# A change to a kernel

A Trainium2 kernel in raw Bass. Each change is traced through the code before it is run; then its result is given, and at the end why.

## The inputs

From the reference program:

~~~python
kernel_name = 'mk_xattn_seq_d4_seqx_r8_4c3444'
~~~

The reference program's inputs, by name, type and shape:

~~~text
x: float32 [8, 128, 256]
ctx_2048: float32 [8, 128, 256]
mask_BxS2_ik0: int32 [8, 128]
mask_BxS2_bf1: bool [8, 128]
mask_Bx1x2048_bf1: bool [8, 1, 256]
L0_xattn_Wqkv0: float32 [3072, 128]
L0_xattn_Wqkv1: float32 [3072, 128]
L0_xattn_Winj0: float32 [3072, 128]
L0_xattn_Winj1: float32 [3072, 128]
L0_xattn_Wo: float32 [128, 1024]
L0_xattn_bo: float32 [128]
L0_xattn_r_w_bias: float32 [16, 64]
L1_xattn_q_w: float32 [256, 256]
L1_xattn_q_b: float32 [256]
L1_xattn_kv_w: float32 [256, 512]
L1_xattn_kv_b: float32 [512]
L1_xattn_out_w: float32 [256, 256]
L1_xattn_out_b: float32 [256]
L1_xattn_postnorm_w: float32 [256]
L1_xattn_mlp_w1: float32 [256, 1024]
L1_xattn_mlp_b1: float32 [1024]
L1_xattn_mlp_w2: float32 [1024, 256]
L1_xattn_mlp_b2: float32 [256]
L2_xattn_ln1_w: float32 [256]
L2_xattn_ln1_b: float32 [256]
L2_xattn_q_w: float32 [256, 256]
L2_xattn_q_b: float32 [256]
L2_xattn_k_w: float32 [256, 256]
L2_xattn_k_b: float32 [256]
L2_xattn_v_w: float32 [256, 256]
L2_xattn_v_b: float32 [256]
L2_xattn_cproj_w: float32 [256, 256]
L2_xattn_cproj_b: float32 [256]
L2_xattn_ln2_w: float32 [256]
L2_xattn_ln2_b: float32 [256]
L2_xattn_fc_w: float32 [256, 1024]
L2_xattn_fc_b: float32 [1024]
L2_xattn_proj_w: float32 [1024, 256]
L2_xattn_proj_b: float32 [256]
L3_xattn_Wq: float32 [128, 128]
L3_xattn_bq: float32 [128]
L3_xattn_Wk: float32 [128, 128]
L3_xattn_bk: float32 [128]
L3_xattn_Wv: float32 [128, 128]
L3_xattn_bv: float32 [128]
~~~

## The kernel

This version passes the check below. Parts that the changes do not touch are left out, as marked.

~~~python
from contextlib import ExitStack
import concourse.bass as bass
from concourse import mybir
from concourse.alu_op_type import AluOpType as ALU
F32 = mybir.dt.float32
BF16 = mybir.dt.bfloat16
I32 = mybir.dt.int32
U8 = mybir.dt.uint8
ACT = mybir.ActivationFunctionType
AX_X = mybir.AxisListType.X
P = 128
B = 8
D = 256
NH = 16
HG = 4
NG = NH // HG
NQKV = 3 * NH * 64
NEG = -(2.0 ** 100)
# ... lines 19 to 21 left out
for _name, _n in (("bo", 1), ("rwb", 8), ("qb1", 2), ("kb1", 2), ("b1", 8), ("qb2", 2), ("kb2", 2),
                  ("fcb", 8), ("bq", 1), ("bk", 1)):
# ... lines 24 to 26 left out
for _name, _n in (("vb1", D), ("ob1", D), ("pw", D), ("b2", D), ("ln1w", D), ("ln1b", D), ("vb2", D),
                  ("cb", D), ("ln2w", D), ("ln2b", D), ("pb", D), ("bv", P)):
    ROWS[_name] = (sum(n for _, n in ROWS.values()), _n)
NROWS = sum(n for _, n in ROWS.values())
# ... lines 31 to 50 stand in the diff
         "q3": ("Qx", 8, 8)}
TAKEN.update({u: ({"q": "Q0", "k": "K0", "v": "V0"}[u[0]], 4, int(u[-1]) + 1) for u in PROJ})
def build(nc, z_in, ctxT_in, ctx_in, mask1, mask2, mask3, w0, wo, w1qk, w1v, w1o, w1a, w1b,
          w2qkv, w2o, w2a, w2b, w3, cols_in, rows_in, ident_in, hmask_in, sel_in, out):
    with ExitStack() as stack:
        def sb(name, shape, dt=F32):
            return stack.enter_context(nc.sbuf_tensor(name, shape, dt))
# ... lines 58 to 61 left out
        MX = [ps(f"MX{i}") for i in range(2)]
        SC = [ps(f"SC{i}") for i in range(2)]
        PV = [ps(f"PV{i}") for i in range(2)]
        GP = [ps(f"GP{i}") for i in range(2)]
        W0 = sb("W0", [P, 6, 4, 512])
        WO = sb("WO", [P, 8, P])
        W1QK = sb("W1QK", [P, 2, 2, D])
        W1V = sb("W1V", [P, 2, D])
        W1O = sb("W1O", [P, NG, D])
        W2QKV = sb("W2QKV", [P, 3, 2, D])
        W2O = sb("W2O", [P, NG, D])
        WA = sb("WA", [P, 2, 1024])
        WB = sb("WB", [P, 8, D])
        W3 = sb("W3", [P, 3, P])
        cols = sb("cols", [P, NCOLS])
        rows = sb("rows", [P, NROWS])
        ident = sb("ident", [P, P])
        identb = sb("identb", [P, P], BF16)
# ... lines 80 to 86 stand in the diff
        Q12 = work[:, 0:NH * P].rearrange("p (h l) -> p h l", l=P)
        Q3 = work[:].rearrange("p (h l) -> p h l", l=D)
        X, T, G = (work[:, 1024 * i:1024 * i + 1024] for i in range(3))
# ... lines 90 to 92 left out
        uC = sb("uC", [P, D])
        hT = sb("hT", [P, 2, D])
        Q0 = sb("Q0", [P, NH, D])
        K0 = sb("K0", [P, 8, D])
        K0b = sb("K0b", [P, 2, 2, D], BF16)
        Qb = sb("Qb", [P, 2, HG, D], BF16)
        V0 = sb("V0", [P, 2, 1024])
        Pr = sb("Pr", [P, 4, 512])
        Psum = sb("Psum", [P, 2, 512])
        mx = sb("mx", [P, 2, 2, HG])
# ... lines 103 to 110 stand in the diff
        K2 = sb("K2", [P, 2, P])
        K2b = sb("K2b", [P, 2, P], BF16)
        V2 = sb("V2", [P, NH, 32])
# ... lines 114 to 120 stand in the diff
        xa = sb("xa", [P, D])
        xb = sb("xb", [P, D])
        oT = sb("oT", [P, 2, P])
        x1 = sb("x1", [P, D])
        x3 = x1
# ... lines 126 to 134 stand in the diff
        m2col = sb("m2col", [P, 1], U8)
        m3row = sb("m3row", [P, D], U8)
        m3col = sb("m3col", [P, 2], U8)
        b1row = sb("b1row", [P, D], BF16)
        b2row = sb("b2row", [P, P], BF16)
        b3row = sb("b3row", [P, D], BF16)
        bcol = sb("bcol", [P, 5])
# ... lines 142 to 146 left out
        scratch = nc.dram_tensor("scratch", [P, NG, D], F32, kind="Internal").ap()
        def col(name, i=0):
            return cols[:, COLS[name][0] + i:COLS[name][0] + i + 1]
        def colrange(name, a, b):
            return cols[:, COLS[name][0] + a:COLS[name][0] + b]
        def row(name):
            return rows[:, ROWS[name][0]:ROWS[name][0] + ROWS[name][1]]
        ld_w0 = [sem(f"ld_w0_{i}") for i in range(6)]
        ld_proj, ld_par, ld_rows, ld_wo, ld_w1, ld_w2, ld_w3, ld_mlp, ld_ctx, ld_res, ld_msk, ld_c3, st_u3, st_out = (
            sem(n) for n in ("ld_proj", "ld_par", "ld_rows", "ld_wo", "ld_w1", "ld_w2", "ld_w3", "ld_mlp", "ld_ctx",
                             "ld_res", "ld_msk", "ld_c3", "st_u3", "st_out"))
        const_p, const_v = sem("const_p"), sem("const_v")
        mx_full = [sem(f"mx_full{i}") for i in range(2)]
        gp_full = [sem(f"gp_full{i}") for i in range(2)]
# ... lines 161 to 169 stand in the diff
                                    "G", "x1", "x3"))
        (s_msk, s_xm, s_nst, s_ninv, s_xn, s_v, s_std, s_o3) = (
            sem("s_" + n) for n in ("msk", "xm", "nst", "ninv", "xn", "v", "std", "o3"))
        v_step, p_step, f_step, v_apart, p_apart = (
            sem(n) for n in ("v_step", "p_step", "f_step", "v_apart", "p_apart"))
# ... lines 175 to 178 left out
        class Order:
            def __init__(self, names, base, b):
                self.names, self.base, self.b = names, base, b
            def at(self, name):
                n = self.names.index(name)
                return n % 2, self.base + n // 2
            def bank_taken(self, name):
# ... lines 186 to 188 left out
                if n < 0:
                    name, k = (PROJ[n], 0) if is_first(self.b) else (BODY[n], self.b - 1)
                else:
                    name = self.names[n]
# ... lines 193 to 199 stand in the diff
            return Order(LAST if is_last(b) else BODY, b * (len(BODY) // 2) + len(PROJ) // 2, b)
        prologue = Order(PROJ, 0, None)
        def mx_bank_taken(b, n):
            L, g, u = MX_UNITS[n - 2]
            k = b - 1 if n < 2 else b
            if u == "T":
# ... lines 206 to 215 stand in the diff
            eng.wait_ge(s, value)
        class Apart:
            def __init__(self, eng, scratch, s, per_batch):
                self.eng, self.scratch, self.s, self.per_batch = eng, scratch, s, per_batch
            def begin(self, b):
                self.b, self.n = b, 0
            def wait(self, *waits):
                for s, v in waits:
                    wait(self.eng, s, v)
                wait(self.eng, self.s, self.b * self.per_batch + self.n)
                self.eng.tensor_tensor(self.scratch, half[:], half[:], ALU.add).then_inc(self.s, 1)
                self.n += 1
            def end(self):
                assert self.n == self.per_batch, self.n
        class Chain:
            def __init__(self, eng, s, per_batch):
                self.eng, self.s, self.per_batch = eng, s, per_batch
            def begin(self, b):
                self.b, self.n = b, 0
            def step(self, instruction, apart=None):
                instruction.then_inc(self.s, 1)
                self.n += 1
                if apart is not None:
                    apart.wait((self.s, self.b * self.per_batch + self.n))
                else:
                    self.eng.wait_ge(self.s, self.b * self.per_batch + self.n)
# ... lines 242 to 248 left out
        def order_of_maxima(L):
            steps = STEPS[L]
            before = [[] for _ in range(NG * steps + 1)]
            for _, g, u in (unit for unit in MX_UNITS if unit[0] == L):
                at = g * steps - 1 if u == "T" else g * steps + u - steps - 1
                before[max(at, -1)].append((g, u))
            return before
        def every_batch(eng, body):
            body(0)
# ... lines 258 to 263 stand in the diff
            def load_mlp(a, c):
                sp.dma_start(WA[:], a).then_inc(ld_mlp, 16)
                sp.dma_start(WB[:], c).then_inc(ld_mlp, 16)
            sp.dma_start(zP[:], z_in[0]).then_inc(ld_proj, 16)
            sp.dma_start(uP[:], ctx_in[0]).then_inc(ld_proj, 16)
            for i in range(6):
                sp.dma_start(W0[:, i], w0[i]).then_inc(ld_w0[i], 16)
                if i == 0:
                    sp.dma_start(cols[:], cols_in).then_inc(ld_par, 16)
                    sp.dma_start(ident[:], ident_in).then_inc(ld_par, 16)
                    sp.dma_start(hmask[:], hmask_in).then_inc(ld_par, 16)
                    sp.dma_start(sel32, sel_in).then_inc(ld_par, 16)
            sp.dma_start(WO[:], wo).then_inc(ld_wo, 16)
            sp.dma_start(rows[:], rows_in.to_broadcast([P, NROWS])).then_inc(ld_rows, 16)
            for dst, src in ((W1QK, w1qk), (W1V, w1v), (W1O, w1o)):
                sp.dma_start(dst[:], src).then_inc(ld_w1, 16)
            load_mlp(w1a, w1b)
            for dst, src in ((W2QKV, w2qkv), (W2O, w2o)):
                sp.dma_start(dst[:], src).then_inc(ld_w2, 16)
# ... lines 283 to 323 left out
        def _(pe):
# ... lines 325 to 348 left out
            def attention(b, o, L, K, Kb, Qf, V, mrow, ready, between=None):
# ... lines 350 to 377 left out
                def shift_rows(g):
                    n = MX_UNITS.index((L, g, "T"))
                    rows_out = MX[n % 2][:].bitcast(BF16)
                    wait(pe, *mx_bank_taken(b, n))
                    pe.wait_ge(nm_ready, 16 * b + 4 * L + g + 1)
                    for s in range(halves):
                        mm = pe.transpose(rows_out[0:8, s * P:s * P + P], nm[:, g % 2, s, :], identb[:])
                    mm.then_inc(mx_full[n % 2], 1)
                def scores(g, u):
                    n = SC_BASE[L] + g * steps + u
                    heads, kc, w = unit_heads(L, g, u)
                    wait(pe, p_ready, SC_N * b + n - 1)
                    if u == 0:
                        pe.wait_ge(nmT_ready, 16 * b + 4 * L + g + 1)
                    for j, h in enumerate(heads):
                        dst = SC[n % 2][:, j * w:j * w + w]
                        pe.matmul(dst, sel[:, h % HG, :], nmT[:, g % 2, 0:w], start=True, stop=False,
                                  skip_group_check=True)
                        mm = pe.matmul(dst, K(h)[:, kc * P:kc * P + P], Qf(h), start=False, stop=True,
                                       skip_group_check=True)
                    mm.then_inc(sc_full, 1)
# ... lines 399 to 414 stand in the diff
                def denominator(c):
                    pe.wait_ge(ps_ready, 8 * b + c + 1)
                    for j in range(2):
                        mm = pe.matmul(PV[c % 2][64 * j:64 * j + 64, D:2 * D], ones[:],
                                       Psum[:, c % 2, j * D:j * D + D], start=True, stop=True,
                                       skip_group_check=True)
                    mm.then_inc(den_done, 1)
                def out_chunk(c):
                    bank, n = o.at("wo")
                    if c == 0:
                        pe.wait_ge(*o.bank_taken("wo"))
                        pe.wait_ge(ld_wo, 16)
                    pe.wait_ge(s_A0, 8 * b + c + 1)
                    mm = pe.matmul(GP[bank][:, 0:D], WO[:, c, :], A0[:, c, :], start=(c == 0), stop=(c == 7),
                                   skip_group_check=True)
                    if c == 7:
                        mm.then_inc(gp_full[bank], 1)
# ... lines 432 to 458 left out
            def body(b):
                o = order_of(b)
                def fill(*names):
                    if not is_last(b):
                        for name in names:
                            project(name, o, b + 1)
                def begin(name, *ready):
                    bank, n = o.at(name)
                    pe.wait_ge(*o.bank_taken(name))
                    for s, v in ready:
                        pe.wait_ge(s, v)
                    return GP[bank], gp_full[bank]
                def transpose_pair(name, src, ready):
                    g, full = begin(name, ready)
                    for c in range(2):
                        mm = pe.transpose(g[:, c * P:c * P + P], src[:, c * P:c * P + P], ident[:])
                    mm.then_inc(full, 1)
                def heads_T(name, W, rhs, width, *ready):
                    g, full = begin(name, *ready)
                    for m in range(2):
                        for c in range(2):
                            mm = pe.matmul(g[:, m * width:m * width + width], W[:, c, m * P:m * P + P], rhs(c),
                                           start=(c == 0), stop=(c == 1), skip_group_check=True)
                    mm.then_inc(full, 1)
# ... lines 483 to 490 stand in the diff
                    g, full = begin(name, *ready)
                    for j in range(4):
                        f = 4 * int(name[1]) + j
                        for c in range(2):
                            mm = pe.matmul(g[:, j * P:j * P + P], WA[:, c, f * P:f * P + P], oT[:, c, :],
                                           start=(c == 0), stop=(c == 1), skip_group_check=True)
                    mm.then_inc(full, 1)
                def mlp_out(name, which):
                    g, full = begin(name)
                    for f in range(8):
                        if f % 4 == 0:
                            pe.wait_ge(s_G, 4 * b + 2 * which + f // 4 + 1)
                        mm = pe.matmul(g[:, 0:D], G[:, f * P:f * P + P], WB[:, f, :], start=(f == 0), stop=(f == 7))
                    mm.then_inc(full, 1)
# ... lines 505 to 552 stand in the diff
                                   start=True, stop=True, skip_group_check=True)
                mm.then_inc(full, 1)
# ... lines 555 to 560 stand in the diff
            pe.wait_ge(const_p, 1)
            pe.wait_ge(ld_par, 64)
            for name in PROJ:
# ... lines 564 to 566 left out
        def _(act):
            def take(o, name):
                bank, n = o.at(name)
                act.wait_ge(gp_full[bank], n + 1)
                return GP[bank]
            def project(name, o):
                g = take(o, name)
                i = int(name[-1])
                if name[0] == "k":
                    act.activation(K0[:, 2 * i:2 * i + 2, :].rearrange("p c l -> p (c l)"), g[:], ACT.Copy)\
                        .then_inc(s_K0, 1)
# ... lines 578 to 580 left out
            def attention(b, L, scale, middle=None, bank_done=None):
# ... lines 582 to 640 left out
            def mlp(b, which, between):
                for i in range(2):
                    h = slice(512 * i, 512 * i + 512)
                    act.wait_ge(s_X, 4 * b + 2 * which + i + 1)
                    act.activation(T[:, h], X[:, h], ACT.Square).then_inc(s_sq, 1)
                between()
                for i in range(2):
                    h = slice(512 * i, 512 * i + 512)
                    act.wait_ge(s_T, 4 * b + 2 * which + i + 1)
                    act.activation(T[:, h], T[:, h], ACT.Tanh, scale=GELU_C).then_inc(s_th, 1)
            def body(b):
                o = order_of(b)
                def fill(*names):
                    if not is_last(b):
                        for name in names:
                            project(name, o)
                def turned(name, dst, s):
                    g = take(o, name)
                    act.activation(dst, g[:, 0:D].rearrange("p (c k) -> p c k", c=2), ACT.Copy).then_inc(s, 1)
                def keys(name, K, Kb, bias, width, s):
                    g = take(o, name)
                    n = width and len(bias)
                    for m in range(n):
                        for dst in (K, Kb):
# ... lines 665 to 696 stand in the diff
                        act.activation(junk, src[:], func, accum_out=stat[:, 4 + i:5 + i]).then_inc(s_nst, 1)
                        act.wait_ge(s_nst, 3 * b + i + 1)
                def sums(i):
                    act.wait_ge(pv_done, SC_N * b + SC_BASE[3] + 8 * i + 8)
                    wait(act, st_u3, 16 * b)
                    act.activation(U3[:, 2 * i:2 * i + 2, :].rearrange("p g i -> p (g i)"), PV[(PV_BASE[3] + i) % 2][:],
                                   ACT.Copy).then_inc(s_U3, 1)
# ... lines 704 to 706 left out
            act.wait_ge(const_p, 1)
            act.wait_ge(ld_par, 64)
            for name in PROJ[4:]:
                project(name, prologue)
            every_batch(act, body)
            std3(B - 1)
        @block.vector
# ... lines 714 to 720 stand in the diff
                return GP[bank]
            def project(name, o):
                g = take(o, name)
                i = int(name[-1])
                for r in range(2):
                    p = slice(64 * r, 64 * r + 64)
                    bias = colrange("rwb", 2 * i, 2 * i + 2)[p].unsqueeze(2).to_broadcast([64, 2, D])
                    ins = dve.tensor_tensor(Q0[p, 4 * i + r:4 * i + r + 3:2, :],
                                            g[p, :].rearrange("p (c l) -> p c l", c=2), bias, ALU.add)
                ins.then_inc(s_Q0, 1)
            def attention(b, L, after_step=None):
                steps = STEPS[L]
                halves = 2 if L in (0, 3) else 1
                def maxima(g, u):
                    n = MX_UNITS.index((L, g, u))
                    dve.wait_ge(mx_full[n % 2], b * (MX_N // 2) + n // 2 + 1)
                    if halves == 2:
                        dst, a = mx[:, g % 2, :, u], 2
                    else:
                        a = HG // steps
                        dst = mx[:, g % 2, 0, a * u:a * u + a]
                    dve.tensor_reduce(dst, MX[n % 2][:].rearrange("p (a k) -> p a k", a=a), AX_X, ALU.max,
                                      negate=True).then_inc(mx_done, 1)
                def split(g):
                    m, hi, lo = mx[:, g % 2, 0:halves], nm[:, g % 2, 0:halves, 0:4], nm[:, g % 2, 0:halves, 4:8]
                    dve.wait_ge(mx_done, SC_N * b + SC_BASE[L] + (g + 1) * steps)
                    chain.step(dve.tensor_copy(hi, m))
                    dve.tensor_tensor(lo, m, hi, ALU.subtract).then_inc(nm_ready, 1)
                def maxima_before(n):
                    for g, u in order_of_maxima(L)[n]:
                        if u != "T":
                            maxima(g, u)
                        if u == steps - 1:
                            split(g)
                maxima_before(-1)
                for n in range(NG * steps):
                    maxima_before(n)
                    if after_step:
# ... lines 759 to 776 stand in the diff
                    dve.scalar_tensor_tensor(
                        out=Q12[:, 8 * i:8 * i + 8, :], in0=g[:, i * P:i * P + P].unsqueeze(1).to_broadcast([P, 8, P]),
                        scalar=col(bias, i), in1=hmask[:, 0:8].unsqueeze(2).to_broadcast([P, 8, P]),
                        op0=ALU.add, op1=ALU.mult).then_inc(s_Qx, 1)
            def block3(b, o, i):
                g = take(o, "q3")
                at = HG * (i % 3)
                if i == 3:
                    dve.wait_ge(sc_full, SC_N * b + SC_BASE[3] + 4)
                dve.scalar_tensor_tensor(
                    out=Q3[:, at:at + HG, :], in0=g[:, 0:D].unsqueeze(1).to_broadcast([P, HG, D]),
                    scalar=col("bq"), in1=hmask[:, 8 + HG * i:8 + HG * i + HG].unsqueeze(2).to_broadcast([P, HG, D]),
                    op0=ALU.add, op1=ALU.mult).then_inc(s_Qx, 1)
            def mlp(b, o, names, bias, which):
                for i, name in enumerate(names):
                    g = take(o, name)
                    h = slice(512 * i, 512 * i + 512)
                    dve.tensor_tensor(X[:, h].rearrange("p (f k) -> p f k", k=P),
                                      g[:].rearrange("p (f k) -> p f k", k=P),
                                      colrange(bias, 4 * i, 4 * i + 4).unsqueeze(2).to_broadcast([P, 4, P]),
                                      ALU.add).then_inc(s_X, 1)
                for i in range(2):
                    h = slice(512 * i, 512 * i + 512)
                    dve.wait_ge(s_sq, 4 * b + 2 * which + i + 1)
                    chain.step(dve.tensor_scalar(T[:, h], T[:, h], GELU_A, 1.0, ALU.mult, ALU.add))
                    dve.tensor_tensor(T[:, h], T[:, h], X[:, h], ALU.mult).then_inc(s_T, 1)
                for i in range(2):
                    h = slice(512 * i, 512 * i + 512)
                    dve.wait_ge(s_th, 4 * b + 2 * which + i + 1)
                    dve.scalar_tensor_tensor(out=G[:, h], in0=T[:, h], scalar=1.0, in1=X[:, h], op0=ALU.add,
                                             op1=ALU.mult).then_inc(s_G, 1)
# ... lines 808 to 825 left out
            def output3(b):
# ... lines 827 to 830 left out
                dve.tensor_tensor(C3[:, 3, :], C3[:, 3, :], m3[:], ALU.mult).then_inc(s_o3, 1)
                ending.end()
            def body(b):
# ... lines 834 to 836 left out
                def fill(*names):
                    if not is_last(b):
                        for name in names:
                            project(name, o)
                def steps0(n):
                    if n == 4:
                        wait(dve, st_u3, 16 * b)
                    if n >= 4 and n % 2 == 0:
                        quotient0(b, (n - 4) // 2)
                    if n == 9 and not is_first(b):
# ... lines 847 to 874 stand in the diff
                dve.wait_ge(s_ssq, b + 1)
                dve.tensor_scalar(stat[:, 1:2], stat[:, 0:1], 1.0 / D, 1e-6, ALU.mult, ALU.add).then_inc(s_var, 1)
                dve.wait_ge(s_pow, 3 * b + 1)
                dve.wait_ge(s_xa, 2 * b + 1)
                dve.scalar_tensor_tensor(out=xb[:], in0=xa[:], scalar=stat[:, 2:3], in1=row("pw"), op0=ALU.mult,
                                         op1=ALU.mult).then_inc(s_xb, 1)
                mlp(b, o, ("m0", "m1"), "b1", 0)
                g = take(o, "w2")
                dve.wait_ge(s_res2, 2 * b + 1)
                dve.scalar_tensor_tensor(out=x1[:], in0=g[:, 0:D], scalar=0.5, in1=res2[:], op0=ALU.mult,
                                         op1=ALU.add).then_inc(s_x1, 1)
                layer_norm(b, x1, (s_x1, b + 1), "ln1w", "ln1b", 2)
                blocks12(o, "q2", "qb2")
# ... lines 888 to 895 stand in the diff
                layer_norm(b, xa, (s_xa, 2 * b + 2), "ln2w", "ln2b", 3)
                mlp(b, o, ("n0", "n1"), "fcb", 1)
                g = take(o, "v3")
                dve.tensor_tensor(V3[:, :, :, 0:8], g[:, 0:D].rearrange("p (c h d) -> p c h d", c=2, d=8),
                                  row("bv").rearrange("p (h d) -> p h d", d=8).unsqueeze(1)
                                  .to_broadcast([P, 2, NH, 8]), ALU.add).then_inc(s_v3, 1)
                g = take(o, "w4")
                dve.wait_ge(s_res2, 2 * b + 2)
                dve.scalar_tensor_tensor(out=x3[:], in0=g[:, 0:D], scalar=0.5, in1=res2[:], op0=ALU.mult,
                                         op1=ALU.add).then_inc(s_x3, 1)
                for i in range(3):
                    block3(b, o, i)
                def steps3(n):
                    if n == 3:
                        block3(b, o, 3)
                    if n == 14:
                        dve.wait_ge(s_nst, 3 * b + 3)
                        dve.reciprocal(stat[:, 7:8], stat[:, 6:7]).then_inc(s_ninv, 1)
                attention(b, 3, steps3)
                chain.end()
                apart.end()
            dve.memset(Q0[:], 0.0)
# ... lines 918 to 924 stand in the diff
            dve.wait_ge(const_v, 1)
            for name in PROJ[:4]:
# ... lines 927 to 929 left out
            end3(B - 1)
            output3(B - 1)
# ... lines 932 to 957 stand in the diff
                power(b, 1)
                power(b, 2)
                pool.wait_ge(s_x1, b + 1)
                pool.tensor_tensor(res1[:], x1[:], row("cb"), ALU.add).then_inc(s_res1, 1)
                power(b, 3)
                pool.tensor_tensor(res2[:], xa[:], row("pb"), ALU.add).then_inc(s_res2, 1)
                pool.wait_ge(s_x3, b + 1)
                pool.wait_ge(s_msk, N_MSK * (b + 1))
                pool.tensor_tensor(xm[:], x3[:], m3[:], ALU.mult).then_inc(s_xm, 1)
# ... lines 967 to 972 left out
                chain.step(pool.tensor_tensor(stat3[:, 1:2], stat3[:, 1:2], half[:], ALU.pow), apart)
                chain.step(pool.tensor_scalar(xn[:], xm[:], stat3[:, 0:1], stat3[:, 1:2], ALU.subtract, ALU.mult))
                pool.tensor_tensor(xn[:], xn[:], m3[:], ALU.mult).then_inc(s_xn, 1)
                chain.end()
                apart.end()
            pool.memset(b1row[:], 0.0)
            pool.memset(b2row[:], 0.0)
# ... lines 980 to 987 stand in the diff
def launch_constants(np):
    ident = np.eye(P, dtype=np.float32)
# ... lines 990 to 1020 left out
    ident, hmask, sel = launch_constants(np)
# ... lines 1022 to 1046 left out
~~~

## The check

Each version is built for the chip and then run in the instruction-level simulator with its race detector on. The run must end, and the outputs must be finite and agree with the reference within bounds. A version can fail by a data race, a semaphore race, a deadlock, NaN or inf, wrong values, a read of memory that it has not written, or a refusal by the build. The simulator fills memory that was never written with NaN and refuses most reads of bytes that still belong to an earlier tile.

## Change 1, to the kernel above

~~~diff
--- before.py
+++ after.py
@@ -31,20 +31,21 @@
 STEPS = {0: 4, 1: 2, 2: 1, 3: 4}
 SC_BASE = {0: 0, 1: 16, 2: 24, 3: 28}
 SC_N = 44
-PV_BASE = {0: 0, 1: 8, 2: 10, 3: 12}
+PV_BASE = {0: 0, 1: 8, 2: 12, 3: 16}
+PV_N = 18
 MX_UNITS = [(L, g, u) for L in range(4) for g in range(NG) for u in [*range(STEPS[L]), "T"]]
 MX_N = len(MX_UNITS)
 N_MSK = 7
-V_STEPS = 16 + 8 + 1 + 4 * 2 + 4 + 8
+V_STEPS = 16 + 8 + 2 + 8 * 2 + 4 + 8
 P_STEPS = 7
 F_STEPS = 7
 PROJ = [f"qp{i}" for i in range(4)] + [f"kp{i}" for i in range(4)] + [f"vp{i}" for i in range(4)]
-BODY = ["wo", PROJ[0], "mean", PROJ[1], PROJ[2], "var", PROJ[3], PROJ[4], PROJ[5], "latT", PROJ[6],
-        "q1", "k1", "v1", "o1", PROJ[7], PROJ[8], "oT", "m0", "m1", "k2", "w2", PROJ[9], PROJ[10],
-        "yT", "q2", "v2", "o2", PROJ[11], "k3", "yT2", "n0", "n1", "v3", "w4", "q3"]
+BODY = ["wo", PROJ[0], "x0T", "v1c", PROJ[1], PROJ[2], "q1", "k1", "v1", PROJ[3], "lat", "o1", PROJ[4], PROJ[5],
+        "oT", "m0", "m1", "k2", PROJ[6], "w2", PROJ[7], PROJ[8], "yT", "q2", "v2", PROJ[9],
+        "o2", PROJ[10], "yT2", "n0", "n1", "k3", "v3", "w4", "q3", PROJ[11]]
 LAST = [u for u in BODY if u not in PROJ]
-TAKEN = {"wo": ("x0", 1, 1), "mean": ("d0", 1, 1), "var": ("sd0", 1, 1), "latT": ("hT", 1, 1),
-         "q1": ("Qx", 8, 2), "k1": ("K1", 1, 1), "v1": ("V1", 1, 1), "o1": ("xa", 2, 1), "oT": ("oT", 3, 1),
+TAKEN = {"wo": ("x0", 1, 1), "x0T": ("hT", 1, 1), "lat": ("lat", 1, 1),
+         "q1": ("Qx", 8, 2), "k1": ("K1", 1, 1), "v1c": ("V1", 2, 1), "v1": ("V1", 2, 2), "o1": ("xa", 2, 1), "oT": ("oT", 3, 1),
          "m0": ("X", 4, 1), "m1": ("X", 4, 2), "k2": ("K2", 1, 1), "w2": ("x1", 1, 1), "yT": ("oT", 3, 2),
          "q2": ("Qx", 8, 4), "v2": ("V2", 1, 1), "o2": ("xa", 2, 2), "k3": ("K3", 1, 1),
          "yT2": ("oT", 3, 3), "n0": ("X", 4, 3), "n1": ("X", 4, 4), "v3": ("v3", 1, 1), "w4": ("x3", 1, 1),
@@ -80,7 +81,7 @@
         hmask = sb("hmask", [P, 8 + 16])
         sel = sb("sel", [P, HG + 1, P], BF16)
         ones = sb("ones", [P, 64])
-        mean_w = sb("mean_w", [P, P])
+        stat0 = sb("stat0", [P, 20])
         work = sb("work", [P, 3 * HG * D])
         sel32 = work[:, 0:(HG + 1) * P].rearrange("p (h k) -> p h k", k=P)
         A0 = work[:, 0:8 * D].rearrange("p (c l) -> p c l", l=D)
@@ -103,8 +104,7 @@
         nm = sb("nm", [P, 2, 2, 8], BF16)
         nmT = sb("nmT", [P, 2, D], BF16)
         U3 = sb("U3", [P, NG, D])
-        x0, d0, sq0, rec = (U3[:, i, :] for i in range(4))
-        lat = d0
+        x0, lat, junk, rec = (U3[:, i, :] for i in range(4))
         K1 = sb("K1", [P, 2, D])
         K1b = sb("K1b", [P, 2, D], BF16)
         V1 = sb("V1", [P, 2, NH, 32])
@@ -114,7 +114,7 @@
         K3 = sb("K3", [P, D])
         K3b = sb("K3b", [P, D], BF16)
         V3 = V1
-        den = rec
+        den = rec[:, 0:P]
         Ax = sb("Ax", [P, NG, P])
         res1 = sb("res1", [P, D])
         res2 = sb("res2", [P, D])
@@ -126,9 +126,6 @@
         stat = sb("stat", [P, 16])
         gate = sb("gate", [P, 2])
         half = sb("half", [P, 1])
-        epsc = sb("epsc", [P, 1])
-        sd0 = sq0
-        junk = sq0
         m1row = sb("m1row", [P, P], I32)
         m1col = sb("m1col", [P, 1], I32)
         m2row = sb("m2row", [P, P], U8)
@@ -161,9 +158,9 @@
         sc_full, pv_done, den_done = sem("sc_full"), sem("pv_done"), sem("den_done")
         mx_done, nm_ready, nmT_ready, p_ready, ps_ready = (
             sem(n) for n in ("mx_done", "nm_ready", "nmT_ready", "p_ready", "ps_ready"))
-        (s_Q0, s_Qb, s_K0, s_V0, s_A0, s_x0, s_d0, s_sq0, s_sd0, s_lat, s_hT, s_Qx, s_K1, s_V1, s_K2,
+        (s_Q0, s_Qb, s_K0, s_V0, s_A0, s_x0, s_var0, s_pow0, s_lat, s_hT, s_Qx, s_K1, s_V1, s_K2,
          s_V2, s_K3, s_v3, s_V3, s_Ax, s_U3) = (sem("s_" + n) for n in (
-             "Q0", "Qb", "K0", "V0", "A0", "x0", "d0", "sq0", "sd0", "lat", "hT", "Qx", "K1", "V1", "K2",
+             "Q0", "Qb", "K0", "V0", "A0", "x0", "var0", "pow0", "lat", "hT", "Qx", "K1", "V1", "K2",
              "V2", "K3", "v3", "V3", "Ax", "U3"))
         (s_res1, s_res2, s_xa, s_ssq, s_var, s_pow, s_xb, s_oT, s_X, s_sq, s_T, s_th, s_G, s_x1, s_x3) = (
             sem("s_" + n) for n in ("res1", "res2", "xa", "ssq", "var", "pow", "xb", "oT", "X", "sq", "T", "th",
@@ -193,7 +190,7 @@
                     k = (0 if self.b is None else self.b + 1) if name in PROJ else self.b
                 tile, per_batch, count = TAKEN[name]
                 return by_tile[tile], per_batch * k + count
-        by_tile = {"x0": s_x0, "d0": s_d0, "sd0": s_sd0, "hT": s_hT, "Qx": s_Qx, "K1": s_K1, "V1": s_V1,
+        by_tile = {"x0": s_x0, "lat": s_lat, "hT": s_hT, "Qx": s_Qx, "K1": s_K1, "V1": s_V1,
                    "xa": s_xa, "oT": s_oT, "X": s_X, "K2": s_K2, "x1": s_x1, "V2": s_V2, "K3": s_K3,
                    "v3": s_v3, "x3": s_x3, "Q0": s_Q0, "K0": s_K0, "V0": s_V0}
         def order_of(b):
@@ -206,10 +203,10 @@
                 return nmT_ready, 16 * k + 4 * L + g + 1
             return mx_done, SC_N * k + SC_BASE[L] + g * STEPS[L] + u + 1
         def pv_bank_taken(b, m):
-            k, m = (b - 1, m + 12) if m < 2 else (b, m - 2)
-            if m < 8:
+            k, m = (b - 1, m + PV_N - 2) if m < 2 else (b, m - 2)
+            if m < PV_BASE[1]:
                 return s_A0, 8 * k + m + 1
-            return (s_Ax, 4 * k + m - 7) if m < 12 else (s_U3, 2 * k + m - 11)
+            return (s_Ax, 8 * k + m - 7) if m < PV_BASE[3] else (s_U3, 2 * k + m - 15)
         def wait(eng, s, value):
             if isinstance(value, int) and value <= 0:
                 return
@@ -258,6 +255,7 @@
             with eng.Fori(1, B - 1) as b:
                 body(b)
             body(B - 1)
+        assert len(BODY) % 2 == len(LAST) % 2 == 0
         block = stack.enter_context(nc.Block())
         @block.sync
         def _(sp):
@@ -399,16 +397,17 @@
                 def pv(g, u):
                     n = SC_BASE[L] + g * steps + u
                     heads, kc, w = unit_heads(L, g, u)
-                    m = 2 * g + u // 2 if L == 0 else PV_BASE[L] + g // 2
+                    m = PV_BASE[L] + {0: 2 * g + u // 2, 3: g // 2}.get(L, g)
                     pe.wait_ge(p_ready, SC_N * b + n + 1)
-                    if (kc == 0 if L == 0 else g % 2 == 0 and u == 0):
+                    if (kc == 0 if L == 0 else u == 0 and (L < 3 or g % 2 == 0)):
                         wait(pe, *pv_bank_taken(b, m))
+                    at = w * (g % 2) if L == 3 else 0
                     for j, h in enumerate(heads):
                         if L == 0:
                             dst, v = PV[m % 2][64 * j:64 * j + 64, 0:D], V[:, kc, h * 64:h * 64 + 64]
                         else:
                             s = 32 * (h % HG)
-                            dst, v = PV[m % 2][s:s + 32, (g % 2) * w:(g % 2) * w + w], V(h, kc)
+                            dst, v = PV[m % 2][s:s + 32, at:at + w], V(h, kc)
                         mm = pe.matmul(dst, v, Pr[:, n % 4, j * w:j * w + w], start=(kc == 0),
                                        stop=(kc == 1 or L == 2), skip_group_check=True)
                     mm.then_inc(pv_done, 1)
@@ -483,8 +482,7 @@
                 def slots_out(name, W, which):
                     g, full = begin(name)
                     for s in range(NG):
-                        if s % 2 == 0:
-                            pe.wait_ge(s_Ax, 4 * b + 2 * which + s // 2 + 1)
+                        pe.wait_ge(s_Ax, 8 * b + 4 * which + s + 1)
                         mm = pe.matmul(g[:, 0:D], Ax[:, s, :], W[:, s, :], start=(s == 0), stop=(s == NG - 1))
                     mm.then_inc(full, 1)
                 def mlp_in(name, *ready):
@@ -505,48 +503,51 @@
                 attention(b, o, 0, lambda h: K0[:, h // 2, :], lambda h: K0b[:, h // HG % 2, h // 2 % 2, :],
                           lambda h: Q0[:, h, :], V0, None, [(s_V0, 4 * b + 4)],
                           lambda: fill(PROJ[0]))
-                g, full = begin("mean", (s_x0, b + 1))
-                pe.matmul(g[:, 0:D], mean_w[:], x0, start=True, stop=True).then_inc(full, 1)
+                transpose_pair("x0T", x0, (s_x0, b + 1))
+                def v1(name, kc, *ready):
+                    g, full = begin(name, *ready)
+                    for c in range(2):
+                        mm = pe.matmul(g[:, 0:D], hT[:, c, kc * P:kc * P + P], W1V[:, c, :],
+                                       start=(c == 0), stop=(c == 1))
+                    mm.then_inc(full, 1)
+                v1("v1c", 0, (ld_ctx, 32 * b + 32), (ld_w1, 48))
                 fill(PROJ[1], PROJ[2])
-                g, full = begin("var", (s_sq0, b + 1))
-                pe.matmul(g[:, 0:D], mean_w[:], sq0, start=True, stop=True).then_inc(full, 1)
-                fill(PROJ[3], PROJ[4], PROJ[5])
-                transpose_pair("latT", lat, (s_lat, b + 1))
-                fill(PROJ[6])
                 heads_T("q1", W1QK[:, 0], lambda c: hT[:, c, P:D], P, (s_hT, b + 1), (ld_w1, 48))
                 heads_T("k1", W1QK[:, 1], lambda c: hT[:, c, :], D, (ld_ctx, 32 * b + 32))
-                g, full = begin("v1")
-                for kc in range(2):
-                    for c in range(2):
-                        mm = pe.matmul(g[:, kc * D:kc * D + D], hT[:, c, kc * P:kc * P + P], W1V[:, c, :],
-                                       start=(c == 0), stop=(c == 1), skip_group_check=True)
+                v1("v1", 1)
+                fill(PROJ[3])
+                g, full = begin("lat")
+                for c in range(2):
+                    mm = pe.transpose(g[:, c * P:c * P + P], hT[:, c, P:D], ident[:])
                 mm.then_inc(full, 1)
                 attention(b, o, 1, lambda h: K1[:, h // 8, :], lambda h: K1b[:, h // 8, :], lambda h: Q12[:, h, :],
                           lambda h, kc: V1[:, kc, h, :], b1row[:],
-                          [(s_K1, b + 1), (s_V1, b + 1), (s_msk, N_MSK * (b + 1))])
+                          [(s_K1, b + 1), (s_V1, 2 * b + 2), (s_msk, N_MSK * b + N_MSK - 1)])
                 slots_out("o1", W1O, 0)
-                fill(PROJ[7], PROJ[8])
+                fill(PROJ[4], PROJ[5])
                 transpose_pair("oT", xb, (s_xb, 3 * b + 1))
                 mlp_in("m0", (s_oT, 3 * b + 1), (ld_mlp, 64 * b + 32))
                 mlp_in("m1")
                 heads_T("k2", W2QKV[:, 1], lambda c: hT[:, c, 0:P], P, (ld_w2, 32))
+                fill(PROJ[6])
                 mlp_out("w2", 0)
-                fill(PROJ[9], PROJ[10])
+                fill(PROJ[7], PROJ[8])
                 transpose_pair("yT", xb, (s_xb, 3 * b + 2))
                 heads_T("q2", W2QKV[:, 0], lambda c: oT[:, c, :], P, (s_oT, 3 * b + 2))
                 g, full = begin("v2")
                 for c in range(2):
                     mm = pe.matmul(g[:, 0:D], hT[:, c, 0:P], W2QKV[:, 2, c, :], start=(c == 0), stop=(c == 1))
                 mm.then_inc(full, 1)
+                fill(PROJ[9])
                 attention(b, o, 2, lambda h: K2[:, h // 8, :], lambda h: K2b[:, h // 8, :], lambda h: Q12[:, h, :],
                           lambda h, kc: V2[:, h, :], b2row[:], [(s_K2, b + 1), (s_V2, b + 1)])
                 slots_out("o2", W2O, 1)
-                fill(PROJ[11])
-                g, full = begin("k3", (ld_w3, 16))
-                pe.matmul(g[:, 0:D], W3[:, 1, :], uC[:], start=True, stop=True).then_inc(full, 1)
+                fill(PROJ[10])
                 transpose_pair("yT2", xb, (s_xb, 3 * b + 3))
                 mlp_in("n0", (s_oT, 3 * b + 3), (ld_mlp, 64 * b + 64))
                 mlp_in("n1")
+                g, full = begin("k3", (ld_w3, 16))
+                pe.matmul(g[:, 0:D], W3[:, 1, :], uC[:], start=True, stop=True).then_inc(full, 1)
                 g, full = begin("v3")
                 for kc in range(2):
                     mm = pe.matmul(g[:, kc * P:kc * P + P], uC[:, kc * P:kc * P + P], W3[:, 2, :],
@@ -555,6 +556,7 @@
                 mlp_out("w4", 1)
                 g, full = begin("q3", (s_x3, b + 1))
                 pe.matmul(g[:, 0:D], W3[:, 0, :], x3[:], start=True, stop=True).then_inc(full, 1)
+                fill(PROJ[11])
                 attention(b, o, 3, lambda h: K3[:], lambda h: K3b[:], lambda h: Q3[:, h % 12, :],
                           lambda h, kc: V3[:, kc, h, :], b3row[:], [(s_K3, b + 1), (s_V3, b + 1)])
             pe.wait_ge(const_v, 1)
@@ -665,32 +667,28 @@
                             ins = act.activation(dst(m), g[:, m * width:m * width + width], ACT.Identity, bias=bias[m])
                     ins.then_inc(s, 1)
                 attention(b, 0, 0.125, middle=None if is_first(b) else lambda: std3(b - 1))
-                act.wait_ge(s_d0, b + 1)
-                act.activation(sq0, d0, ACT.Square).then_inc(s_sq0, 1)
-                g = take(o, "var")
-                act.activation(sd0, g[:, 0:D], ACT.Sqrt, bias=epsc[:]).then_inc(s_sd0, 1)
-                fill(PROJ[4], PROJ[5])
-                turned("latT", hT[:, :, P:D], s_hT)
-                fill(PROJ[6])
                 keys("k1", lambda m: K1[:, m, :], lambda m: K1b[:, m, :], [col("kb1", 0), col("kb1", 1)], D, s_K1)
+                g = take(o, "lat")
+                act.activation(lat, g[:, 0:D], ACT.Copy).then_inc(s_lat, 1)
                 attention(b, 1, 1.0 / 16)
                 act.wait_ge(s_xa, 2 * b + 1)
                 act.activation(junk, xa[:], ACT.Square, accum_out=stat[:, 0:1]).then_inc(s_ssq, 1)
-                fill(PROJ[7], PROJ[8])
+                fill(PROJ[4], PROJ[5])
                 turned("oT", oT[:], s_oT)
                 mlp(b, 0, lambda: keys("k2", lambda m: K2[:, m, :], lambda m: K2b[:, m, :],
                                        [col("kb2", 0), col("kb2", 1)], P, s_K2))
-                fill(PROJ[9], PROJ[10])
+                fill(PROJ[6], PROJ[7], PROJ[8])
                 turned("yT", oT[:], s_oT)
+                fill(PROJ[9])
                 attention(b, 2, 0.25)
-                fill(PROJ[11])
-                keys("k3", lambda m: K3[:], lambda m: K3b[:], [col("bk")], D, s_K3)
+                fill(PROJ[10])
                 turned("yT2", oT[:], s_oT)
                 def squares():
                     act.wait_ge(s_v3, b + 1)
                     act.activation(V3[:, :, :, 8:16], V3[:, :, :, 0:8], ACT.Square).then_inc(s_V3, 1)
-                mlp(b, 1, lambda: None)
+                mlp(b, 1, lambda: keys("k3", lambda m: K3[:], lambda m: K3b[:], [col("bk")], D, s_K3))
                 squares()
+                fill(PROJ[11])
                 def norm_sums():
                     act.wait_ge(s_xm, b + 1)
                     for i, (src, func) in enumerate(((xm, ACT.Copy), (xm, ACT.Square), (m3, ACT.Copy))):
@@ -714,7 +712,7 @@
         def _(dve):
             chain = Chain(dve, v_step, V_STEPS)
             ending = Chain(dve, f_step, F_STEPS)
-            apart = Apart(dve, gate[:, 1:2], v_apart, 6)
+            apart = Apart(dve, gate[:, 1:2], v_apart, 11)
             def take(o, name):
                 bank, n = o.at(name)
                 dve.wait_ge(gp_full[bank], n + 1)
@@ -759,18 +757,17 @@
                         after_step(n)
             def quotient0(b, c):
                 dve.wait_ge(den_done, 8 * b + c + 1)
-                wait(dve, s_Ax, 4 * b) if c == 0 else dve.wait_ge(s_A0, 8 * b + c)
+                wait(dve, s_Ax, 8 * b) if c == 0 else dve.wait_ge(s_A0, 8 * b + c)
                 chain.step(dve.reciprocal(rec, PV[c % 2][:, D:2 * D]))
                 dve.tensor_tensor(A0[:, c, :], PV[c % 2][:, 0:D], rec, ALU.mult).then_inc(s_A0, 1)
-            def quotient(b, L, i):
-                bank = PV[(PV_BASE[L] + i) % 2][:, 0:D]
-                used = 2 * (L - 1) + i
-                apart.wait((s_Ax, 4 * b + used) if used else (s_A0, 8 * b + 8),
-                           (pv_done, SC_N * b + SC_BASE[L] + (2 * i + 2) * STEPS[L]))
+            def quotient(b, L, g):
+                bank = PV[(PV_BASE[L] + g) % 2][:, 0:P]
+                used = NG * (L - 1) + g
+                apart.wait((s_Ax, 8 * b + used) if used else (s_A0, 8 * b + 8),
+                           (pv_done, SC_N * b + SC_BASE[L] + (g + 1) * STEPS[L]))
                 chain.step(dve.stream_shuffle(den, bank, [16 + r % 16 for r in range(32)]))
                 chain.step(dve.reciprocal(den, den))
-                dve.tensor_tensor(Ax[:, 2 * i:2 * i + 2, :].rearrange("p g k -> p (g k)"), bank, den, ALU.mult)\
-                    .then_inc(s_Ax, 1)
+                dve.tensor_tensor(Ax[:, g, :], bank, den, ALU.mult).then_inc(s_Ax, 1)
             def blocks12(o, name, bias):
                 g = take(o, name)
                 for i in range(2):
@@ -847,28 +844,39 @@
                         end3(b - 1)
                     if n == 15 and not is_first(b):
                         output3(b - 1)
+                def v1(name, kc):
+                    g = take(o, name)
+                    dve.tensor_tensor(V1[:, kc, :, 0:16], g[:, 0:D].rearrange("p (h d) -> p h d", d=16),
+                                      row("vb1").rearrange("p (h d) -> p h d", d=16), ALU.add).then_inc(s_V1, 1)
                 attention(b, 0, steps0)
                 for c in (6, 7):
                     quotient0(b, c)
+                fill(PROJ[0])
                 dve.wait_ge(ld_res, 16 * b + 16)
-                fill(PROJ[0])
                 g = take(o, "wo")
                 dve.scalar_tensor_tensor(out=x0, in0=g[:, 0:D], scalar=col("bo"), in1=zR[:], op0=ALU.add,
                                          op1=ALU.add).then_inc(s_x0, 1)
-                g = take(o, "mean")
-                dve.wait_ge(s_x0, b + 1)
-                dve.tensor_tensor(d0, x0, g[:, 0:D], ALU.subtract).then_inc(s_d0, 1)
-                fill(PROJ[1], PROJ[2], PROJ[3])
-                dve.wait_ge(s_sd0, b + 1)
-                chain.step(dve.reciprocal(x0, sd0))
-                dve.tensor_tensor(lat, d0, x0, ALU.mult).then_inc(s_lat, 1)
+                g = take(o, "x0T")
+                for c in range(2):
+                    ins = dve.bn_stats(stat0[:, 6 * c:6 * c + 6], g[:, c * P:c * P + P])
+                chain.step(ins, apart)
+                for c in range(2):
+                    ins = dve.bn_aggr(stat0[:, 12 + 2 * c:14 + 2 * c], stat0[:, 6 * c:6 * c + 6])
+                chain.step(ins)
+                dve.tensor_scalar(stat0[:, 16:18], stat0[:, 13:16:2], 1e-5, None, ALU.add).then_inc(s_var0, 1)
+                dve.wait_ge(s_pow0, b + 1)
+                for c in range(2):
+                    ins = dve.tensor_scalar(hT[:, c, P:D], g[:, c * P:c * P + P], stat0[:, 12 + 2 * c:13 + 2 * c],
+                                            stat0[:, 18 + c:19 + c], ALU.subtract, ALU.mult)
+                ins.then_inc(s_hT, 1)
+                v1("v1c", 0)
+                fill(PROJ[1], PROJ[2])
                 blocks12(o, "q1", "qb1")
-                g = take(o, "v1")
-                dve.tensor_tensor(V1[:, :, :, 0:16], g[:].rearrange("p (c h d) -> p c h d", c=2, d=16),
-                                  row("vb1").rearrange("p (h d) -> p h d", d=16).unsqueeze(1)
-                                  .to_broadcast([P, 2, NH, 16]), ALU.add).then_inc(s_V1, 1)
-                attention(b, 1, lambda n: quotient(b, 1, 0) if n == 6 else None)
-                quotient(b, 1, 1)
+                v1("v1", 1)
+                fill(PROJ[3])
+                attention(b, 1, lambda n: quotient(b, 1, (n - 4) // 2) if n >= 4 and n % 2 == 0 else None)
+                quotient(b, 1, 2)
+                quotient(b, 1, 3)
                 g = take(o, "o1")
                 dve.wait_ge(s_res1, 2 * b + 1)
                 dve.tensor_tensor(xa[:], g[:, 0:D], res1[:], ALU.add).then_inc(s_xa, 1)
@@ -888,8 +896,9 @@
                 g = take(o, "v2")
                 dve.tensor_tensor(V2[:, :, 0:16], g[:, 0:D].rearrange("p (h d) -> p h d", d=16),
                                   row("vb2").rearrange("p (h d) -> p h d", d=16), ALU.add).then_inc(s_V2, 1)
-                attention(b, 2, lambda n: quotient(b, 2, 0) if n == 3 else None)
-                quotient(b, 2, 1)
+                attention(b, 2, lambda n: quotient(b, 2, n - 3) if n == 3 else None)
+                for g in (1, 2, 3):
+                    quotient(b, 2, g)
                 g = take(o, "o2")
                 dve.wait_ge(s_res1, 2 * b + 2)
                 dve.tensor_tensor(xa[:], g[:, 0:D], res1[:], ALU.add).then_inc(s_xa, 1)
@@ -918,7 +927,6 @@
             dve.memset(nmT[:], 0.0)
             dve.memset(V1[:], 1.0)
             dve.memset(V2[:], 1.0)
-            dve.memset(epsc[:], 1e-5)
             dve.wait_ge(ld_par, 64)
             dve.tensor_copy(identb[:], ident[:])
             dve.tensor_copy(sel[:], sel32).then_inc(const_v, 1)
@@ -932,26 +940,30 @@
         @block.gpsimd
         def _(pool):
             chain = Chain(pool, p_step, P_STEPS)
-            apart = Apart(pool, gate[:, 0:1], p_apart, 3)
+            apart = Apart(pool, gate[:, 0:1], p_apart, 4)
             def power(b, k):
                 pool.wait_ge(s_var, 3 * b + k)
                 pool.tensor_tensor(stat[:, 2:3], stat[:, 1:2], half[:], ALU.pow).then_inc(s_pow, 1)
             def body(b):
                 chain.begin(b)
                 apart.begin(b)
+                apart.wait((p_ready, SC_N * b), (ld_msk, 112 * b + 112))
+                for dst, src, value in (
+                        (b1row[0:1, 0:P], m1row[0:1, :], NEG), (b2row[0:1, :], m2row[0:1, :], NEG),
+                        (b3row[0:1, :], m3row[0:1, :], NEG), (bcol[:, 0:1], m1col[:], NEG / 16),
+                        (bcol[:, 2:3], m2col[:], NEG / 4), (bcol[:, 3:5], m3col[:], NEG * 8.0 ** -0.5)):
+                    pool.tensor_scalar(dst, src, 0.0, value, ALU.is_equal, ALU.mult).then_inc(s_msk, 1)
                 for c in range(8):
                     n = 2 * c
                     pool.wait_ge(p_ready, SC_N * b + n + 2)
                     wait(pool, den_done, 8 * b + c - 1)
                     pool.tensor_tensor(Psum[:, c % 2, :], Pr[:, n % 4, :], Pr[:, (n + 1) % 4, :], ALU.add)\
                         .then_inc(ps_ready, 1)
-                apart.wait((s_o3, b), (ld_msk, 112 * b + 112))
-                for dst, src, value in (
-                        (b1row[0:1, 0:P], m1row[0:1, :], NEG), (b2row[0:1, :], m2row[0:1, :], NEG),
-                        (b3row[0:1, :], m3row[0:1, :], NEG), (bcol[:, 0:1], m1col[:], NEG / 16),
-                        (bcol[:, 2:3], m2col[:], NEG / 4), (bcol[:, 3:5], m3col[:], NEG * 8.0 ** -0.5)):
-                    pool.tensor_scalar(dst, src, 0.0, value, ALU.is_equal, ALU.mult).then_inc(s_msk, 1)
+                apart.wait((s_o3, b))
                 pool.tensor_scalar(m3[:], m3row[:], 0.0, None, ALU.add).then_inc(s_msk, 1)
+                pool.wait_ge(s_var0, b + 1)
+                pool.tensor_tensor(stat0[:, 18:20], stat0[:, 16:18], half[:].to_broadcast([P, 2]), ALU.pow)\
+                    .then_inc(s_pow0, 1)
                 pool.wait_ge(s_lat, b + 1)
                 pool.tensor_tensor(res1[:], lat, row("ob1"), ALU.add).then_inc(s_res1, 1)
                 pool.tensor_tensor(res2[:], lat, row("b2"), ALU.add).then_inc(s_res2, 1)
@@ -980,8 +992,7 @@
             pool.memset(b3row[:], 0.0)
             pool.memset(bcol[:], 0.0)
             pool.memset(half[:], -0.5)
-            pool.memset(ones[:], 1.0)
-            pool.memset(mean_w[:], 1.0 / P).then_inc(const_p, 1)
+            pool.memset(ones[:], 1.0).then_inc(const_p, 1)
             pool.wait_ge(const_p, 1)
             pool.wait_ge(ld_rows, 16)
             every_batch(pool, body)
~~~

### Trace

1. Hunks in order.
- Constants: `PV_BASE`, new `PV_N = 18`, `V_STEPS`, `BODY`, `TAKEN`.
- SBUF: `stat0` replaces `mean_w`; `epsc`, `sd0` and `sq0` go; `lat`, `junk`, `rec` are U3 slots 1, 2, 3; `den` is the first 128 columns of `rec`.
- Semaphores: `s_var0`, `s_pow0` in; `s_d0`, `s_sq0`, `s_sd0` out. `pv_bank_taken` is rewritten.
- PE: one PV bank per group in layers 1 and 2; `slots_out` waits per slot; `x0T`, `v1c`, `lat` units; k3 and the projections move.
- ACT: variance work goes, a `lat` copy comes, fills move.
- DVE: apart count 11, per-group quotients, bn_stats norm written straight into hT, V1 in two halves.
- Pool: apart count 4, masks move to the front, a second power, `const_p` now on `ones`.

2. Counts. DVE chain steps per batch: 16 splits, 8 in `quotient0`, 2 in the new norm, 8 quotients × 2, 4 in the MLPs, 8 in the layer norms. That equals the new `V_STEPS` of 54. DVE aparts: the old 6 were 4 quotients plus 2; now 8 + 1 + 2 = 11. Pool: 3 + 1 = 4. All agree.

3. GP order. BODY has 36 names and LAST 24, so both are even. PE issues wo/P0, x0T, v1c, P1, P2, q1, k1, v1, P3, lat, o1, P4, P5, oT, m0, m1, k2, P6, w2, P7, P8, yT, q2, v2, P9, o2, P10, yT2, n0, n1, k3, v3, w4, q3, P11. That is BODY. From x0T on, each consumer takes its own units in this relative order: DVE x0T, v1c, P1, P2, q1, v1, P3, o1, m0, m1, w2, q2, v2, o2, n0, n1, v3, w4, q3; ACT k1, lat, P4, P5, oT, k2, P6, P7, P8, yT, P9, P10, yT2, k3, P11.

4. Bank waits by hand. x0T (n=2) waits `s_x0` b+1. P1 (4) waits `s_hT` b+1, which comes after both DVE reads of the bank. P2 (5) waits `s_V1` 2b+1. v1 (8) waits `s_Qx` 8b+2. lat (10) waits `s_V1` 2b+2. P4 (12) waits `s_lat`. w4 (33) waits `s_K3`. P11 (35) waits `s_x3`. In LAST: x0T 1, v1c 2 (wo), q1 3 (`s_hT`), k1 4 (`s_V1` 2b+1), lat 6 (`s_K1`), oT 8 (`s_lat`). None waits on a later unit.

5. Is the wrap still right? For n < 0 outside the first batch the code takes `(BODY[n], self.b - 1)`. BODY[-1] is now PROJ[11], and the unit run in body b-1 belongs to batch b. The value becomes 4(b-1)+4 = 4b, while the ACT copy that frees bank 1 brings `s_V0` to 4b+4. At b=1, P0 waits 4 where 8 is the true count, so this wait alone does not protect the bank. Attention 0 of the same body, however, is given ready list `[(s_V0, 4 * b + 4)]`, because it reads V0 for batch b. PE executes waits in stream order, and `between` runs inside that attention. The place of the ready wait relative to `between` is left out. In the last body x0T at n=1 follows the whole attention and is covered plainly. For P0 the cover holds provided the ready wait precedes `between`, which is natural since the first pv needs it.

6. PV banks. m = 0..7, 8..11, 12..15, 16..17. m=8 waits `s_A0` 8b+7; m=10 maps to 8, giving `s_Ax` 8b+1; m=16 maps to 14, 8b+7; m=17, 8b+8. Next batch's m=0 maps to 16, `s_U3` 2(b-1)+1. PV_N is even, so bank parity holds. Layers 1 and 2 write four disjoint quadrants at columns 0:128, with start on kc 0. `sums` reads PV[(16+i)%2], matching `PV_BASE[L] + g//2`.

7. Could the finer quotients deadlock? In layer 1, pv(2) needs quotient 0, which DVE runs at n=4 after `maxima_before(4)`. The last maximum (g=3, u=1) has at = 6+1-3 = 4, so all are already done. Quotient 0 needs pv_done 44b+16+2, which is group 0 only. In layer 2 the maxima end at n=1 and quotient 0 at n=3 needs one pv. Quotients 1, 2, 3 then alternate with pv. No cycle. `slots_out` waits 8b+4·which+s+1, the matching counts.

8. den reuse: each quotient waits the previous `s_Ax`, or `s_A0` 8b+8 for the first; `quotient0` at c=0 waits `s_Ax` 8b. Shapes are all [128,128].

9. New norm. x0 is channels by positions; the old `mean_w` averaged over 128 partitions. x0T puts positions on partitions, and bn_stats runs over the 128 channels. bn_aggr writes mean and variance at 12,13 and 14,15; `13:16:2` names 13 and 15. Adding 1e-5 and raising to -0.5 gives 18 and 19. hT = (g - mean)·rstd. The transposes of hT[:, c, P:D] give `lat` back in channel layout. The values match the old formula.

10. Are the small reads ordered? The bn_stats pair is followed by a chain wait plus an apart instruction, the bn_aggr pair by a chain wait. Pool waits `s_var0`; DVE waits `s_pow0`. The Trainium skill's VectorE page warns that back-to-back DVE reads need a semaphore; these have one. VectorE's queue is strict FIFO by the PSUM page, so the increment on the last of a pair covers the first. Next batch's Pool write of 18:20 follows `s_var0`, which follows the DVE reads.

11. Pool's place: it reaches `s_var0` after eight Psum adds and `s_o3` b. `output3(b-1)` runs at n=15 of the same attention 0, ahead of x0, so no cycle.

12. Masks at the front. They overwrite b3row and bcol, last used in attention 3 of b-1. `p_ready` 44b means every exp of b-1 is finished, and the mask matmuls precede those. m3 still waits `s_o3`. PE waits 7b+6, exactly the six masks; xm waits 7(b+1). Could `ld_msk` now block Psum for ever? Only if the mask load sits behind a wait on attention 0 of its own batch; those SP lines are left out.

13. V1 and V3 share storage. v1c in b+1 follows DVE's `den_done` waits of that batch, which PE raises after attention 3 of b. Columns 16:32 stay ones. v1c reads hT's context half after `ld_ctx` 32b+32 and W1V after `ld_w1` 48.

14. U3: ACT writes lat after PE, which followed DVE past `wait(dve, st_u3, 16 * b)`. junk is slot 2, den slot 3, lat slot 1, so none overlap while Pool reads lat. `const_p` now rides on the last memset, after `half`.

15. k3: K3 is written by ACT between the squares and tanh, before attention 3, which waits `s_K3`. uC is still read by k3 and then v3. P11's later place could matter to SP's reload order, which is left out.

16. Weighing. No printed line gives a certain fault. The riskiest access is P0's write of GP bank 1 after the too-weak wrapped wait; `(s_V0, 4 * b + 4)` in attention 0's ready list closes it. The mask load's unseen placement is the second risk. The forecast is a pass.

Verdict before the run: it passes the check (chance of passing: 77 in 100).

### Result

The version passed the check.

## Why change 1 passed

A near version failed with a data race:

~~~text
PsumBankConflict: PSUM bank conflict (core 0): DVE READ(GP0) and the earlier PE WRITE(GP0) both use PSUM bank 6, partitions 0-31, and nothing orders them: the earlier instruction is PE instruction #912 and engine DVE is only synchronized with PE instructions through #911.
Prior Instruction I-1703 :  PE Matmult wait:S[s_A0]>=R[PE_tmp_1671] out=[dt.float32@GP0_set:[[512, 128], [1, 256]]] in=[dt.float32@work_set+1792:[[3072, 128], [1, 256]], dt.float32@WO_set+896:[[1024, 128], [1, 128]]] start_tensor_calc=False stop_tensor_calc=True tile_size=(128, 128) tile_position=(0, 0)  update:S[gp_full0]++1
[cut]
~~~

From that version to this one (the hunks that bear on the fault; 3 others are left out):

~~~diff
--- before.py
+++ after.py
@@ -41,10 +41,10 @@
 F_STEPS = 7
 PROJ = [f"qp{i}" for i in range(4)] + [f"kp{i}" for i in range(4)] + [f"vp{i}" for i in range(4)]
-BODY = ["wo", PROJ[0], "x0T", PROJ[1], PROJ[2], "q1", "k1", "v1", PROJ[3], "lat", "o1", PROJ[4], PROJ[5],
+BODY = ["wo", PROJ[0], "x0T", "v1c", PROJ[1], PROJ[2], "q1", "k1", "v1", PROJ[3], "lat", "o1", PROJ[4], PROJ[5],
         "oT", "m0", "m1", "k2", PROJ[6], "w2", PROJ[7], PROJ[8], "yT", "q2", "v2", PROJ[9],
         "o2", PROJ[10], "yT2", "n0", "n1", "k3", "v3", "w4", "q3", PROJ[11]]
 LAST = [u for u in BODY if u not in PROJ]
 TAKEN = {"wo": ("x0", 1, 1), "x0T": ("hT", 1, 1), "lat": ("lat", 1, 1),
-         "q1": ("Qx", 8, 2), "k1": ("K1", 1, 1), "v1": ("V1", 1, 1), "o1": ("xa", 2, 1), "oT": ("oT", 3, 1),
+         "q1": ("Qx", 8, 2), "k1": ("K1", 1, 1), "v1c": ("V1", 2, 1), "v1": ("V1", 2, 2), "o1": ("xa", 2, 1), "oT": ("oT", 3, 1),
          "m0": ("X", 4, 1), "m1": ("X", 4, 2), "k2": ("K2", 1, 1), "w2": ("x1", 1, 1), "yT": ("oT", 3, 2),
          "q2": ("Qx", 8, 4), "v2": ("V2", 1, 1), "o2": ("xa", 2, 2), "k3": ("K3", 1, 1),
@@ -257,4 +256,5 @@
                 body(b)
             body(B - 1)
+        assert len(BODY) % 2 == len(LAST) % 2 == 0
         block = stack.enter_context(nc.Block())
         @block.sync
@@ -505,13 +505,15 @@
                           lambda: fill(PROJ[0]))
                 transpose_pair("x0T", x0, (s_x0, b + 1))
+                def v1(name, kc, *ready):
+                    g, full = begin(name, *ready)
+                    for c in range(2):
+                        mm = pe.matmul(g[:, 0:D], hT[:, c, kc * P:kc * P + P], W1V[:, c, :],
+                                       start=(c == 0), stop=(c == 1))
+                    mm.then_inc(full, 1)
+                v1("v1c", 0, (ld_ctx, 32 * b + 32), (ld_w1, 48))
                 fill(PROJ[1], PROJ[2])
                 heads_T("q1", W1QK[:, 0], lambda c: hT[:, c, P:D], P, (s_hT, b + 1), (ld_w1, 48))
                 heads_T("k1", W1QK[:, 1], lambda c: hT[:, c, :], D, (ld_ctx, 32 * b + 32))
-                g, full = begin("v1")
-                for kc in range(2):
-                    for c in range(2):
-                        mm = pe.matmul(g[:, kc * D:kc * D + D], hT[:, c, kc * P:kc * P + P], W1V[:, c, :],
-                                       start=(c == 0), stop=(c == 1), skip_group_check=True)
-                mm.then_inc(full, 1)
+                v1("v1", 1)
                 fill(PROJ[3])
                 g, full = begin("lat")
@@ -843,4 +845,8 @@
                     if n == 15 and not is_first(b):
                         output3(b - 1)
+                def v1(name, kc):
+                    g = take(o, name)
+                    dve.tensor_tensor(V1[:, kc, :, 0:16], g[:, 0:D].rearrange("p (h d) -> p h d", d=16),
+                                      row("vb1").rearrange("p (h d) -> p h d", d=16), ALU.add).then_inc(s_V1, 1)
                 attention(b, 0, steps0)
                 for c in (6, 7):
@@ -864,10 +870,8 @@
                                             stat0[:, 18 + c:19 + c], ALU.subtract, ALU.mult)
                 ins.then_inc(s_hT, 1)
+                v1("v1c", 0)
                 fill(PROJ[1], PROJ[2])
                 blocks12(o, "q1", "qb1")
-                g = take(o, "v1")
-                dve.tensor_tensor(V1[:, :, :, 0:16], g[:].rearrange("p (c h d) -> p c h d", c=2, d=16),
-                                  row("vb1").rearrange("p (h d) -> p h d", d=16).unsqueeze(1)
-                                  .to_broadcast([P, 2, NH, 16]), ALU.add).then_inc(s_V1, 1)
+                v1("v1", 1)
                 fill(PROJ[3])
                 attention(b, 1, lambda n: quotient(b, 1, (n - 4) // 2) if n >= 4 and n % 2 == 0 else None)
~~~

The easiest place to break is the GP counting. `Order.at` returns `n % 2, self.base + n // 2`, and the base grows by `b * (len(BODY) // 2)`. The code's rule is that this holds only if each body uses both banks equally, so `BODY` must be even. Adding `"v1c"` makes 36 names, 18 per bank, and `LAST` 24. The assert only guards this.

The near version has 35 and 23. Bank 0 gets 18 units per body while the base advances 17. The prologue leaves `gp_full0` at 6 and body 0 raises it to 24. For `wo` of the next body the base is 6 + 17 = 23, so DVE's wait for 24 is already met by `PROJ[11]` of body 0. The message names this pair: a PE matmul from `work` and `WO` (the `wo` unit, updating `gp_full0`) and a DVE read of GP0, ordered only through PE instruction #911, not #912. The iteration is inferred from the count.

The PSUM page agrees that a TensorE write and a VectorE read on one bank and quadrant must be ordered; on a chip the near version would risk a collision error and stale data (not run). In the passing version 18 + 6 = 24 makes DVE wait for 25, which only the new `wo` supplies.

The trace in hindsight. The forecast was right. Step 3 decided it in part: it recounted 36 and 24 and noted "so both are even", but never tied this to `len(BODY) // 2` in the base, and step 16 named P0's wait as the riskiest access instead. Step 5's weak value, 4b against 4b+4, recounts correctly and stands in the passing version; its cover by `(s_V0, 4 * b + 4)` rests on an unseen position of `between`. Step 11 leans on the unseen bodies of `end3` and `output3`, step 12 on unseen SP lines, and step 2 takes the layer-norm counts from a constant. Step 10's claim that the last increment of a pair covers the first rests on the FIFO queue the page states. The pass shows the simulator found these orders sufficient, nothing about the chip.

To carry over. When a change adds or removes a unit in a list whose index picks one of two banks and whose length divided by two sets the next batch's semaphore base, check that every such list stays even and recompute the first wait of the second batch.
